# Reworked start of the fused last stage: a separate gather buffer for the second batch pair, and a new order in the first trips of the Pool, Vector and Tensor groups

A Trainium2 kernel in raw Bass, reviewed for correctness before it was run.

## The reference

~~~python
import numpy as np
import jax
import jax.numpy as jnp
def _softmax(x, axis=-1):
    return jax.nn.softmax(x, axis=axis)
def _gelu(x):
    return jax.nn.gelu(x, approximate=True)
def _silu(x):
    return jax.nn.silu(x)
def _sigmoid(x):
    return jax.nn.sigmoid(x)
def _layernorm(x, axis=-1, eps=1e-05):
    m = jnp.mean(x, axis=axis, keepdims=True)
    v = jnp.var(x, axis=axis, keepdims=True)
    return (x - m) / jnp.sqrt(v + eps)
def _scatter_add(tgt, idx, src, axis=0):
    return tgt.at[idx].add(src)
def _segment_sum(src, seg, n):
    return jax.ops.segment_sum(src, seg, n)
kernel_name = 'mk_seq_postln_d2_jaxref_r8_543aa2'
def setup_inputs(seed: int=0):
    np.random.seed(seed)
    _w = jnp.asarray
    def _L0_attn_setup():
        import jax, jax.numpy as jnp
        import numpy as np
        B, S, D = (4, 256, 128)
        def _gaussian_mask(seq_len, dtype):
            pos = jnp.arange(seq_len, dtype=dtype)
            center = seq_len / 2
            sigma = seq_len / 4
            m = jnp.exp(-0.5 * ((pos - center) / sigma) ** 2)
            return m[None, None, :]
        key = jax.random.key(seed)
        ks = jax.random.split(key, 9)
        sc = 1.0 / np.sqrt(D)
        return {'x': jax.random.normal(ks[0], (B, S, D), dtype=jnp.float32), 'Wq': jax.random.normal(ks[1], (D, D), dtype=jnp.float32) * sc, 'bq': jnp.zeros((D,), dtype=jnp.float32), 'Wk': jax.random.normal(ks[2], (D, D), dtype=jnp.float32) * sc, 'bk': jnp.zeros((D,), dtype=jnp.float32), 'Wv': jax.random.normal(ks[3], (D, D), dtype=jnp.float32) * sc, 'bv': jnp.zeros((D,), dtype=jnp.float32), 'Wo': jax.random.normal(ks[4], (D, D), dtype=jnp.float32) * sc, 'bo': jnp.zeros((D,), dtype=jnp.float32)}
    _L0_attn_in = _L0_attn_setup()
    def _L0_ffn_setup():
        import jax, jax.numpy as jnp
        import numpy as np
        B, S, H, F, E, K = (4, 256, 128, 448, 8, 2)
        CAP_FACTOR = 1.25
        def _moe_forward(hidden_states, gate_w, w1, w2, w3):
            b, s, h = hidden_states.shape
            dtype = hidden_states.dtype
            x = hidden_states.reshape(-1, h)
            router_logits = x @ gate_w.T
            expert_weights = jax.nn.softmax(router_logits.astype(jnp.float32), axis=1)
            _, selected_experts = jax.lax.top_k(expert_weights, K)
            top_k_idx = selected_experts.reshape(b, s, K)
            probs = expert_weights.reshape(b, s, E)
            capacity = int(s * K / E * CAP_FACTOR)
            expert_mask = jax.nn.one_hot(top_k_idx, E, dtype=jnp.int32)
            mask_fused = expert_mask.reshape(b, s * K, E)
            count_fused = jnp.cumsum(mask_fused, axis=1)
            count = count_fused.reshape(b, s, K, E)
            trunc_mask = expert_mask * (count <= capacity).astype(jnp.int32)
            combined_mask = trunc_mask.sum(axis=2)
            masked_probs = probs * combined_mask
            pos_fused = mask_fused * count_fused
            pos = pos_fused.reshape(b, s, K, E)
            combined_pos = pos.sum(axis=2) * combined_mask
            pos_in_cap = jax.nn.one_hot(combined_pos, capacity + 1, dtype=jnp.int32)
            combine_mask = masked_probs[..., None] * pos_in_cap
            combine_mask = combine_mask[..., 1:].astype(dtype)
            dispatch_mask = (combine_mask != 0).astype(dtype)
            dispatch = jnp.einsum('bsm,bsec->ebcm', hidden_states, dispatch_mask)
            h1 = jnp.einsum('ebcm,emh->ebch', dispatch, w1)
            h3 = jnp.einsum('ebcm,emh->ebch', dispatch, w3)
            expert_out = jnp.einsum('ebch,ehm->ebcm', jax.nn.silu(h1) * h3, w2)
            final = jnp.einsum('ebcm,bsec->bsm', expert_out, combine_mask)
            return final
        key = jax.random.key(seed)
        k1, k2, k3, k4, k5 = jax.random.split(key, 5)
        s_h = 1.0 / np.sqrt(H)
        s_f = 1.0 / np.sqrt(F)
        return {'hidden_states': jax.random.normal(k1, (B, S, H), dtype=jnp.float32), 'gate_w': jax.random.normal(k2, (E, H), dtype=jnp.float32) * s_h, 'w1': jax.random.normal(k3, (E, H, F), dtype=jnp.float32) * s_h, 'w2': jax.random.normal(k4, (E, F, H), dtype=jnp.float32) * s_f, 'w3': jax.random.normal(k5, (E, H, F), dtype=jnp.float32) * s_h}
    _L0_ffn_in = _L0_ffn_setup()
    def _L1_attn_setup():
        import jax, jax.numpy as jnp
        import numpy as np
        DIM = 128
        SQRT_DIM = float(np.sqrt(DIM))
        key = jax.random.key(seed)
        inputs = jax.random.normal(key, (512, 4, DIM), dtype=jnp.float32)
        return {'inputs': inputs}
    _L1_attn_in = _L1_attn_setup()
    def _L1_ffn_setup():
        import jax, jax.numpy as jnp
        import numpy as np
        D_MODEL, D_FF, RANK = (128, 512, 32)
        B, S = (4, 512)
        key = jax.random.key(seed)
        ks = jax.random.split(key, 7)
        return {'x': jax.random.normal(ks[0], (B, S, D_MODEL), dtype=jnp.float32), 'U1': jax.random.normal(ks[1], (D_MODEL, RANK), dtype=jnp.float32) * 0.02, 'V1': jax.random.normal(ks[2], (RANK, D_FF), dtype=jnp.float32) * 0.02, 'b1': jnp.zeros((D_FF,), dtype=jnp.float32), 'U2': jax.random.normal(ks[3], (D_FF, RANK), dtype=jnp.float32) * 0.02, 'V2': jax.random.normal(ks[4], (RANK, D_MODEL), dtype=jnp.float32) * 0.02, 'b2': jnp.zeros((D_MODEL,), dtype=jnp.float32)}
    _L1_ffn_in = _L1_ffn_setup()
    _d = {'L0_attn_x': _L0_attn_in['x'], 'L0_attn_Wq': _L0_attn_in['Wq'], 'L0_attn_bq': _L0_attn_in['bq'], 'L0_attn_Wk': _L0_attn_in['Wk'], 'L0_attn_bk': _L0_attn_in['bk'], 'L0_attn_Wv': _L0_attn_in['Wv'], 'L0_attn_bv': _L0_attn_in['bv'], 'L0_attn_Wo': _L0_attn_in['Wo'], 'L0_attn_bo': _L0_attn_in['bo'], 'L0_ffn_gate_w': _L0_ffn_in['gate_w'], 'L0_ffn_w1': _L0_ffn_in['w1'], 'L0_ffn_w2': _L0_ffn_in['w2'], 'L0_ffn_w3': _L0_ffn_in['w3'], 'L1_ffn_U1': _L1_ffn_in['U1'], 'L1_ffn_V1': _L1_ffn_in['V1'], 'L1_ffn_b1': _L1_ffn_in['b1'], 'L1_ffn_U2': _L1_ffn_in['U2'], 'L1_ffn_V2': _L1_ffn_in['V2'], 'L1_ffn_b2': _L1_ffn_in['b2']}
    _x0 = _d['L0_attn_x']
    _d['L0_attn_x'] = jax.random.normal(jax.random.fold_in(jax.random.key(seed), 1), (4, 1024, 128), dtype=_x0.dtype)
    del _x0
    return _d
def reference(L0_attn_x, L0_attn_Wq, L0_attn_bq, L0_attn_Wk, L0_attn_bk, L0_attn_Wv, L0_attn_bv, L0_attn_Wo, L0_attn_bo, L0_ffn_gate_w, L0_ffn_w1, L0_ffn_w2, L0_ffn_w3, L1_ffn_U1, L1_ffn_V1, L1_ffn_b1, L1_ffn_U2, L1_ffn_V2, L1_ffn_b2):
    def _L0_attn_ref(x, Wq, bq, Wk, bk, Wv, bv, Wo, bo):
        import jax, jax.numpy as jnp
        import numpy as np
        B, S, D = (4, 256, 128)
        def _gaussian_mask(seq_len, dtype):
            pos = jnp.arange(seq_len, dtype=dtype)
            center = seq_len / 2
            sigma = seq_len / 4
            m = jnp.exp(-0.5 * ((pos - center) / sigma) ** 2)
            return m[None, None, :]
        d = x.shape[-1]
        Q = x @ Wq.T + bq
        K = x @ Wk.T + bk
        V = x @ Wv.T + bv
        scores = jnp.einsum('bqd,bkd->bqk', Q, K) / jnp.sqrt(jnp.asarray(d, x.dtype))
        scores = scores * _gaussian_mask(x.shape[1], x.dtype)
        attn = jax.nn.softmax(scores, axis=-1)
        out = jnp.einsum('bqk,bkd->bqd', attn, V)
        return out @ Wo.T + bo
    def _L0_ffn_ref(hidden_states, gate_w, w1, w2, w3):
        import jax, jax.numpy as jnp
        import numpy as np
        B, S, H, F, E, K = (4, 256, 128, 448, 8, 2)
        CAP_FACTOR = 1.25
        def _moe_forward(hidden_states, gate_w, w1, w2, w3):
            b, s, h = hidden_states.shape
            dtype = hidden_states.dtype
            x = hidden_states.reshape(-1, h)
            router_logits = x @ gate_w.T
            expert_weights = jax.nn.softmax(router_logits.astype(jnp.float32), axis=1)
            _, selected_experts = jax.lax.top_k(expert_weights, K)
            top_k_idx = selected_experts.reshape(b, s, K)
            probs = expert_weights.reshape(b, s, E)
            capacity = int(s * K / E * CAP_FACTOR)
            expert_mask = jax.nn.one_hot(top_k_idx, E, dtype=jnp.int32)
            mask_fused = expert_mask.reshape(b, s * K, E)
            count_fused = jnp.cumsum(mask_fused, axis=1)
            count = count_fused.reshape(b, s, K, E)
            trunc_mask = expert_mask * (count <= capacity).astype(jnp.int32)
            combined_mask = trunc_mask.sum(axis=2)
            masked_probs = probs * combined_mask
            pos_fused = mask_fused * count_fused
            pos = pos_fused.reshape(b, s, K, E)
            combined_pos = pos.sum(axis=2) * combined_mask
            pos_in_cap = jax.nn.one_hot(combined_pos, capacity + 1, dtype=jnp.int32)
            combine_mask = masked_probs[..., None] * pos_in_cap
            combine_mask = combine_mask[..., 1:].astype(dtype)
            dispatch_mask = (combine_mask != 0).astype(dtype)
            dispatch = jnp.einsum('bsm,bsec->ebcm', hidden_states, dispatch_mask)
            h1 = jnp.einsum('ebcm,emh->ebch', dispatch, w1)
            h3 = jnp.einsum('ebcm,emh->ebch', dispatch, w3)
            expert_out = jnp.einsum('ebch,ehm->ebcm', jax.nn.silu(h1) * h3, w2)
            final = jnp.einsum('ebcm,bsec->bsm', expert_out, combine_mask)
            return final
        return _moe_forward(hidden_states, gate_w, w1, w2, w3)
    def _L1_attn_ref(inputs):
        import jax, jax.numpy as jnp
        import numpy as np
        DIM = 128
        SQRT_DIM = float(np.sqrt(DIM))
        x = jnp.transpose(inputs, (1, 0, 2))
        scores = jnp.einsum('bsd,btd->bst', x, x) / SQRT_DIM
        attn = jax.nn.softmax(scores, axis=-1)
        out = jnp.einsum('bst,btd->bsd', attn, x)
        return jnp.transpose(out, (1, 0, 2))
    def _L1_ffn_ref(x, U1, V1, b1, U2, V2, b2):
        import jax, jax.numpy as jnp
        import numpy as np
        D_MODEL, D_FF, RANK = (128, 512, 32)
        B, S = (4, 512)
        P = jnp.einsum('bsd,dr->bsr', x, U1)
        H = jax.nn.gelu(jnp.einsum('bsr,rf->bsf', P, V1) + b1)
        Q = jnp.einsum('bsf,fr->bsr', H, U2)
        return jnp.einsum('bsr,rd->bsd', Q, V2) + b2
    x = L0_attn_x
    x = _layernorm(x + _L0_attn_ref(x, L0_attn_Wq, L0_attn_bq, L0_attn_Wk, L0_attn_bk, L0_attn_Wv, L0_attn_bv, L0_attn_Wo, L0_attn_bo), axis=-1)
    x = _layernorm(x + _L0_ffn_ref(x, L0_ffn_gate_w, L0_ffn_w1, L0_ffn_w2, L0_ffn_w3), axis=-1)
    x = _layernorm(x + _L1_attn_ref(x), axis=-1)
    x = _layernorm(x + _L1_ffn_ref(x, L1_ffn_U1, L1_ffn_V1, L1_ffn_b1, L1_ffn_U2, L1_ffn_V2, L1_ffn_b2), axis=-1)
    return x
_drawn_inputs = setup_inputs
def setup_inputs(seed=0):
    import zlib
    import numpy as np
    out = dict(_drawn_inputs(seed))
    spreads = {'L0_attn_bq': (0.0, 0.606),
     'L0_attn_bk': (0.0, 2.0),
     'L0_attn_bv': (0.0, 0.1),
     'L0_attn_bo': (0.0, 0.1),
     'L1_ffn_b1': (0.0, 0.8),
     'L1_ffn_b2': (0.0, 0.306)}
    factors = {'L1_ffn_U1': 8.0, 'L1_ffn_V1': 8.0, 'L1_ffn_U2': 8.0, 'L1_ffn_V2': 8.0}
    for name, (base, spread) in spreads.items():
        noise = np.random.default_rng([zlib.crc32(name.encode()), seed]).standard_normal(out[name].shape)
        drawn = base * np.exp(spread * noise) if base else spread * noise
        out[name] = jnp.asarray(drawn.astype(out[name].dtype))
    for name, factor in factors.items():
        out[name] = (out[name] * factor).astype(out[name].dtype)
    return out
~~~

## The kernel before

This version passed the check below.

Parts that the change does not touch are left out, as marked.

~~~python
from contextlib import ExitStack
import numpy as np
import concourse.bass as bass
from concourse import mybir
F32 = mybir.dt.float32
F32R = mybir.dt.float32r
U32 = mybir.dt.uint32
ALU = mybir.AluOpType
ACT = mybir.ActivationFunctionType
AX = mybir.AxisListType
P = 128
B, S, D = 4, 1024, 128
E, K, F = 8, 2, 448
CAP = int(S * K / E * 1.25)
DFF, RANK = 512, 32
EPS = 1e-5
T = S // P
NT = B * T
PAIRS = B // 2
SLOTS = 2 * CAP
Q = SLOTS // P
J = PAIRS * E
ROWS = J * SLOTS
FT = F - 3 * P
HALF = SLOTS // 2
NU = 8
SUB = 32
NJ = P // SUB
FC = DFF // P
C_ID, C_TRI, C_ONE, C_BLK = 0, P, 2 * P, 3 * P
C_BASE = 4 * P
C_TRASH = C_BASE + B * K * T
C_IOTA = C_TRASH + B * K * T
C_END = C_IOTA + E
class Steps:
    def __init__(self, eng, sem):
        self.eng, self.sem, self.n = eng, sem, 0
    def add(self, ins):
        ins.then_inc(self.sem, 1)
        self.n += 1
    def wait(self, back=0):
# ... lines 42 to 46 left out
def live(n, count=T):
    return not isinstance(n, int) or 0 <= n < count
def after_first(n):
    return not isinstance(n, int) or n > 0
ORDER = (0, 1, 2, 6, 3, 4, 7, 5)
FULL = tuple(sum(o < 6 for o in ORDER[:k + 1]) for k in range(len(ORDER)))
def unit_bank(k):
    return (2, 4, 0)[k % 3]
def build(nc, xT, x, wqT, wkT, wv, woT, bq, bk, bv, bo, gateT, w13, w2, u1T, v1, u2T, v2, b1, b2, consts, gmask, out):
    ctx = ExitStack()
    with ctx:
        def sb(name, shape, dt=F32):
            return ctx.enter_context(nc.sbuf_tensor(name, shape, dt))
        def sem(name):
            return ctx.enter_context(nc.semaphore(name))
        x_slots = nc.dram_tensor("x_slots", (ROWS + NT * P * K, D), F32, kind="Internal").ap()
        y_slots = nc.dram_tensor("y_slots", (ROWS, D), F32, kind="Internal").ap()
# ... lines 64 to 82 left out
        mhalf = sb("mhalf", [P, T])
        xT_s, xn_s, xb_s = sb("xT_s", [P, S]), sb("xn_s", [P, T, D]), sb("xb_s", [P, T, D])
        KT, V = sb("KT", [P, S]), sb("V", [P, T, D])
        QTh, QTl, KTh, KTl = (sb(n, [P, S], F32R) for n in ("QTh", "QTl", "KTh", "KTl"))
        prob = sb("prob", [P, 2, S])
        PT = sb("PT", [P, T, P])
# ... lines 89 to 96 left out
        lsum, linv, pr = sb("lsum", [P, T]), sb("linv", [P, T]), sb("pr", [P, T, E])
        top, tix = sb("top", [P, T, E]), sb("tix", [P, T, E], U32)
        tixf = sb("tixf", [P, K, T])
        oh = sb("oh", [P, K, T, E])
# ... lines 101 to 105 left out
        row_g, row_d = sb("row_g", [P, K * T]), sb("row_d", [P, K * T])
        row_s, row_t = sb("row_s", [P, K * T]), sb("row_t", [P, K * T])
        sidx = sb("sidx", [P, K * T], U32)
        gidx = sb("gidx", [P, B, K * T], U32)
        wts = sb("wts", [P, B, K * T])
        Xn = sb("Xn", [P, 2, Q * D])
        XTh, XTl = sb("XTh", [P, 2, SLOTS], F32R), sb("XTl", [P, 2, SLOTS], F32R)
        w13_s = sb("w13_s", [P, 2, 2 * F])
        w13h, w13l = sb("w13h", [P, 2, 2 * F], F32R), sb("w13l", [P, 2, 2 * F], F32R)
        w2_s = sb("w2_s", [P, 2, 4, D])
        sil = sb("sil", [P, 3, HALF])
        G = sb("G", [P, 2, 4, SLOTS])
        Ys = sb("Ys", [P, 2, Q * D])
        gi_s, wt_s = sb("gi_s", [P, 2 * K], U32), sb("wt_s", [P, 2 * K])
        GA = sb("GA", [P, 2 * K, D])
        mr2, nb2 = sb("mr2", [P, B]), sb("nb2", [P, B])
        x2 = sb("x2", [P, B, D])
        st2, mv2, ve2, rs2 = sb("st2", [P, B, 6]), sb("mv2", [P, B, 2]), sb("ve2", [P, B]), sb("rs2", [P, B])
        x2T = sb("x2T", [P, NJ, B * SUB])
        xv = sb("xv", [P, NJ, D + 1])
        inv3 = sb("inv3", [P, NJ])
        p3, pm3 = sb("p3", [P, NJ, P]), sb("pm3", [P, NJ, P])
        h3 = sb("h3", [P, NJ, D])
        st3, mv3, ve3, rs3 = sb("st3", [P, NJ, 6]), sb("mv3", [P, NJ, 2]), sb("ve3", [P, NJ]), sb("rs3", [P, NJ])
        x3, x3b = sb("x3", [P, NJ, D]), sb("x3b", [P, 2, NJ, D])
        x3T = sb("x3T", [P, NJ * P])
        H = prob[:, :, :].rearrange("p h (c n) -> p (h c) n", n=NJ * P)
        h4 = sb("h4", [P, NJ, D])
        st4, mv4, ve4, rs4 = sb("st4", [P, NJ, 6]), sb("mv4", [P, NJ, 2]), sb("ve4", [P, NJ]), sb("rs4", [P, NJ])
        x4 = sb("x4", [P, NJ, D])
        PS = ctx.enter_context(nc.psum_tensor("PS", [P, 8, 512], F32))
        s_ldw = sem("s_ldw")
        s_ldb = sem("s_ldb")
        s_ldv = sem("s_ldv")
        s_ld0 = sem("s_ld0")
        s_ld1 = sem("s_ld1")
        s_xT = sem("s_xT")
        s_xn = sem("s_xn")
        s_zero = sem("s_zero")
        s_x1all = sem("s_x1all")
        s_Xn = [sem("s_Xn0"), sem("s_Xn1")]
        s_w13 = [sem("s_w130"), sem("s_w131")]
        s_w = [sem("s_w0"), sem("s_w1")]
        s_yst = [sem("s_yst0"), sem("s_yst1")]
        s_out = sem("s_out")
        s_init = sem("s_init")
        s_xb = sem("s_xb")
        s_rs1 = sem("s_rs1")
        s_sc = sem("s_sc")
        s_pool = sem("s_pool")
        s_ga = sem("s_ga")
        s_rs2, s_rs3, s_rs4 = sem("s_rs2"), sem("s_rs3"), sem("s_rs4")
        s_prep_mm = sem("s_prep_mm")
        s_prep_ev = sem("s_prep_ev")
        s_bvw = sem("s_bvw")
        s_k_mm, s_q_mm, s_v_mm = sem("s_k_mm"), sem("s_q_mm"), sem("s_v_mm")
        s_k_ev = sem("s_k_ev")
        s_kh, s_kl = sem("s_kh"), sem("s_kl")
        s_qh, s_ql = sem("s_qh"), sem("s_ql")
        s_v_ev = sem("s_v_ev")
        s_s = sem("s_s")
        s_max = sem("s_max")
        s_exp = sem("s_exp")
        s_t = sem("s_t")
        s_e = sem("s_e")
        s_pv = sem("s_pv")
        s_o = sem("s_o")
# ... lines 173 to 189 left out
        s_ye, s_ye1 = sem("s_ye"), sem("s_ye1")
        s_comb = sem("s_comb")
        s_nb2 = sem("s_nb2")
        s_var2, s_var3, s_var4 = sem("s_var2"), sem("s_var3"), sem("s_var4")
        s_x2 = sem("s_x2")
        s_x2T_mm, s_x2T_ev = sem("s_x2T_mm"), sem("s_x2T_ev")
        s_xv_mm, s_xv_ev = sem("s_xv_mm"), sem("s_xv_ev")
        s_s3 = sem("s_s3")
        s_p3 = sem("s_p3")
# ... lines 199 to 211 left out
        def _(sp):
            def load(dst, src, s):
                sp.dma_start(dst, src).then_inc(s, 16)
            load(xT_s[:, :], xT[:, 0:S], s_xT)
            load(wkT_s[:, :], wkT, s_ldw)
# ... lines 217 to 281 left out
            def output(g):
                sp.wait_ge(s_x4, g + 1)
                for b in range(B):
                    load(out[b, bass.ds(g * P, P), :].rearrange("(j s) d -> s j d", s=SUB),
                         x4[b * SUB:(b + 1) * SUB, :, :], s_out)
            with sp.Fori(0, T) as g:
                output(g)
            sp.wait_ge(s_out, 16 * B * T)
        @block.gpsimd
        def _(pool):
# ... lines 292 to 294 left out
            pool.memset(mhalf[:, :], -0.5).then_inc(s_init, 1)
            pool.memset(xv[:, :, D:D + 1], 1.0).then_inc(s_init, 1)
            pool.memset(both[:, 0:4, :], 0.0).then_inc(s_init, 1)
            pool.memset(upto[:, :, 0:4, :], 0.0).then_inc(s_init, 1)
            def x_plus_bias(b):
                if not isinstance(b, int) or b > 0:
                    pool.wait_ge(s_o, T * b)
                else:
                    pool.wait_ge(s_prep_ev, 2)
                pool.wait_ge(s_xn, 16 * b + 16)
                pool.tensor_tensor(xb_s[:, :, :], xn_s[:, :, :], beff[:, None, :].to_broadcast([P, T, D]),
                                   ALU.add).then_inc(s_xb, 1)
            def scatter(r):
# ... lines 308 to 310 left out
                for k in range(K):
                    for t in range(T):
                        pool.indirect_dma_start(x_slots[:, :], bass.IndirectOffsetOnAxis(ap=sidx[:, k * T + t:k * T + t + 1], axis=0),
                                                x1b[:, t, :], None).then_inc(s_sc, 16)
            def rstd1(b):
                pool.wait_ge(s_var1, b + 1)
                pool.tensor_tensor(rs1[:, :], ve1[:, :], mhalf[:, :], ALU.pow).then_inc(s_rs1, 1)
            pool.wait_ge(s_init, 6)
            x_plus_bias(0)
            rstd1(0)
            with pool.Fori(1, B) as b:
                x_plus_bias(b)
                scatter(b - 1)
                rstd1(b)
            scatter(B - 1)
            def gather_indices(pair, g):
                n = pair * T + g
                if after_first(n):
                    pool.wait_ge(s_comb, n)
                for src, dst in ((gidx, gi_s), (wts, wt_s)):
                    own.add(pool.tensor_copy(dst[:, :], src[:, 2 * pair:2 * pair + 2, :].rearrange("p b (k t) -> p (b k) t", k=K)[:, :, g]))
                own.close()
            def gather_rows(pair, i):
                pool.indirect_dma_start(GA[:, i, :], None, y_slots[0:(pair + 1) * E * SLOTS, :],
                                        bass.IndirectOffsetOnAxis(ap=gi_s[:, i:i + 1], axis=0)).then_inc(s_ga, 16)
            def rstd(n, var, s_var, r, s_rs):
                pool.wait_ge(s_var, n + 1)
                pool.tensor_tensor(r[:, :], var[:, :], mhalf[:, 0:NJ], ALU.pow).then_inc(s_rs, 1)
            for u in range(2):
                pool.wait_ge(s_yst[u], 16 * (E // 2))
            with pool.Fori(0, T) as g:
                gather_indices(0, g)
                for n in range(2 * K):
                    gather_rows(0, n)
            gather_indices(1, 0)
            for u in range(2):
                pool.wait_ge(s_yst[u], 16 * (J // 2))
            for n in range(2 * K):
                gather_rows(1, n)
            def group(g):
                if live(g - 1):
                    pool.wait_ge(s_x3, g)
                    if after_first(g - 1) and after_first(g - 2):
                        pool.wait_ge(s_h4, g - 2)
                    pool.tensor_tensor(x3b[:, bass.ds((g + 1) % 2, 1), :, :].rearrange("p o j d -> p (o j) d"), x3[:, :, :],
                                       b2_s[:, None, :].to_broadcast([P, NJ, D]), ALU.add).then_inc(s_x3b, 1)
                if live(g + 2):
                    gather_indices(1, g + 2)
                    gather_rows(1, 0)
                    gather_rows(1, 1)
                if live(g + 1):
                    rstd(g + 1, ve2, s_var2, rs2, s_rs2)
                    pool.wait_ge(s_rs2, g + 2)
                    own.add(pool.tensor_tensor(mr2[:, :], mv2[:, :, 0], rs2[:, :], ALU.mult))
                    own.close()
                    pool.tensor_tensor(nb2[:, :], zeros[:, 0:B], mr2[:, :], ALU.subtract).then_inc(s_nb2, 1)
                if live(g + 2):
                    gather_rows(1, 2)
                if live(g - 2):
                    rstd(g - 2, ve4, s_var4, rs4, s_rs4)
                if live(g + 2):
                    gather_rows(1, 3)
                if live(g):
                    rstd(g, ve3, s_var3, rs3, s_rs3)
            for g in range(-1, 2):
                group(g)
            with pool.Fori(2, T - 2) as g:
                group(g)
            for g in range(T - 2, T + 2):
                group(g)
        @block.scalar
        def _(act):
            def load_table(function):
                act.activation(warm[:, :], zeros[:, 0:1], function)
            def exps(g, t):
                act.wait_ge(s_max, g + 1)
# ... lines 387 to 394 left out
            def v_out(b, h):
                act.wait_ge(s_v_mm, 2 * b + h + 1)
                act.activation(V[:, 4 * h:4 * h + 4, :], PS[:, 6 + h, :].rearrange("p (t d) -> p t d", t=4), ACT.Copy).then_inc(s_v_ev, 1)
            def router_out(r, n, dst, cols):
                act.wait_ge(s_r_mm, 4 * r + n + 1)
                act.activation(dst, PS[:, 7, 0:cols], ACT.Copy).then_inc(s_r_ev, 1)
            def router_exp(r):
                act.wait_ge(s_lsh, r + 1)
                act.activation(lex[:, :, :], lsh[:, :, :], ACT.Exp).then_inc(s_lex, 1)
            def body(b, first=False, last=False, extra=lambda t: None):
                for t in range(T):
                    g = b * T + t
                    if t == 2 and not first:
                        router_exp(b - 1)
                    act.wait_ge(s_t, g + 1)
                    act.activation(PT[:, :, :].rearrange("p (h k) n -> p h (k n)", h=2), PS[:, 4:6, :], ACT.Copy).then_inc(s_e, 1)
                    if t < 2 and not first:
                        router_out(b - 1, t, x1T[:, t * 512:(t + 1) * 512], 512)
                    if t == 4 and not first:
# ... lines 414 to 429 left out
            for dst, src in ((bk_s, bk), (gm, gmask), (bq_s, bq)):
                act.dma_start(dst[:, :], src).then_inc(s_ldb, 16)
            act.wait_ge(s_init, 1)
            load_table(ACT.Exp)
# ... lines 434 to 445 left out
            def slots_T(j, u):
                act.wait_ge(s_XT_mm, j + 1)
                act.activation(XTh[:, u, 0:512], PS[:, 0, :], ACT.Copy)
                act.activation(XTh[:, u, 512:SLOTS], PS[:, 1, 0:SLOTS - 512], ACT.Copy).then_inc(s_XTh, 1)
            def w13_high(j, u, n):
                act.wait_ge(s_w13[u], 16 * (n + 1))
# ... lines 452 to 456 left out
            def results_out(j, u, stored):
# ... lines 458 to 460 left out
                act.activation(Ys[:, u, 512:Q * D], PS[:, 7, 0:Q * D - 512], ACT.Copy).then_inc(s_ye1, 1)
            def pass_(j, u, m, between=lambda k: None, late=lambda: None):
                for k in range(2, NU):
                    silu(j, k)
# ... lines 465 to 472 left out
                results_out(j, u, m)
            def ahead(t):
                if t == 5:
                    w13_high(0, 0, 0)
# ... lines 477 to 507 left out
            def gelu(g, c):
                act.wait_ge(s_f1, FC * g + c + 1)
                act.activation(H[:, c, :], PS[:, 5 + c % 2, :], ACT.Gelu_apprx_tanh, bias=b1_s[:, c:c + 1]).then_inc(s_gelu, 1)
            def copy_out(mm, n, dst, bank, ev):
                act.wait_ge(mm, n)
                act.activation(dst, PS[:, bank, :].rearrange("p (k n) -> p k n", k=4), ACT.Copy).then_inc(ev, 1)
            TURNS = ((0, 1), (2, ), (3, ), ())
            def ln2(g, b):
                if b == 0:
                    act.wait_ge(s_nb2, g + 1)
                ins = act.activation(x2[:, b, :], x1_all[:, bass.ds(b * T + g, 1), :].rearrange("p o d -> p (o d)"), ACT.Identity,
                                     bias=nb2[:, b:b + 1], scale=rs2[:, b:b + 1])
                if b == B - 1:
                    ins.then_inc(s_x2, 1)
            def group(g):
                if live(g):
                    if after_first(g):
                        act.wait_ge(s_h3, g)
                    act.wait_ge(s_s3, g + 1)
                    act.activation(p3[:, :, :], PS[:, 2, :].rearrange("p (j n) -> p j n", j=NJ), ACT.Exp, scale=float(D) ** -0.5).then_inc(s_p3, 1)
                    copy_out(s_xv_mm, g + 1, xv[:, :, 0:D], 1, s_xv_ev)
                if live(g - 1):
# ... lines 530 to 548 left out
        def _(dve):
            own = Steps(dve, s_own)
            def k_out(b):
                dve.wait_ge(s_k_mm, b + 1)
                dve.scalar_tensor_tensor(out=KT[:, :].rearrange("p (h n) -> p h n", h=2), in0=PS[:, 0:2, :],
                                         scalar=bk_s[:, 0:1], in1=gm[:, :].rearrange("p (h n) -> p h n", h=2),
                                         op0=ALU.add, op1=ALU.mult).then_inc(s_k_ev, 1)
            def k_low(b):
                dve.wait_ge(s_kh, b + 1)
# ... lines 558 to 563 left out
            def row_max(g, t):
                dve.wait_ge(s_s, g + 1)
                dve.tensor_reduce(nmax[:, t:t + 1], PS[:, 2 * (t % 2):2 * (t % 2) + 2, :], AX.XY, ALU.max, negate=True).then_inc(s_max, 1)
            def residual(g, t):
                dve.wait_ge(s_exp, g + 1)
# ... lines 569 to 571 left out
                dve.scalar_tensor_tensor(out=h1[:, t, :], in0=PS[:, 6, 0:D], scalar=rinv[:, t:t + 1],
                                         in1=xb_s[:, t, :], op0=ALU.mult, op1=ALU.add).then_inc(s_o, 1)
                dve.wait_ge(s_o, g + 1)
                own.add(dve.bn_stats(st1[:, t, :], h1[:, t, :]))
                own.wait()
                own.add(dve.bn_aggr(mv1[:, t, :], st1[:, t, :]))
            def var1(b):
                own.wait()
                dve.tensor_scalar(ve1[:, :], mv1[:, :, 1], EPS, None, ALU.add).then_inc(s_var1, 1)
            def ln1(b, first=False):
                dve.wait_ge(s_rs1, b + 1)
                if not first:
                    dve.wait_ge(s_sc, 16 * K * T * b)
                    dve.wait_ge(s_x1all, 16 * b)
                for t in range(T):
                    ins = dve.tensor_scalar(x1b[:, t, :], h1[:, t, :], mv1[:, t, 0:1], rs1[:, t:t + 1], ALU.subtract, ALU.mult)
                ins.then_inc(s_x1, 1)
            def router_shift(r):
                dve.wait_ge(s_r_ev, 4 * r + 3)
                own.add(dve.tensor_reduce(lmx[:, :], lg[:, :, :], AX.X, ALU.max))
                own.wait()
                dve.tensor_tensor(lsh[:, :, :], lg[:, :, :], lmx[:, :, None].to_broadcast([P, T, E]), ALU.subtract).then_inc(s_lsh, 1)
            def router_top(r):
                dve.wait_ge(s_lex, r + 1)
# ... lines 596 to 625 left out
            def router_rows(r):
# ... lines 627 to 638 left out
                dve.tensor_tensor(sidx[:, :], row_t[:, :], trash_tab[:, r, :], ALU.add).then_inc(s_idx, 1)
            def body(b, first=False, last=False, extra=lambda t: None):
                for t in range(T):
                    g = b * T + t
# ... lines 643 to 669 left out
            dve.wait_ge(s_ldv, 16 * 4)
            dve.tensor_copy(bv_wide[:, :], bv_s[:, 0:1].to_broadcast([P, P])).then_inc(s_bvw, 1)
            dve.wait_ge(s_ldb, 16 * 3)
            k_out(0)
# ... lines 674 to 686 left out
            dve.wait_ge(s_ld0, 16 * 4)
            body(0, first=True)
            with dve.Fori(1, B - 1) as b:
                body(b)
            def gated(j, u, k):
                dve.wait_ge(s_sil, NU * j + k + 1)
                c, h = ORDER[k] // 2, ORDER[k] % 2
                if c < 3:
                    dve.wait_ge(s_h, 6 * j + FULL[k])
                if c < 3:
                    dve.tensor_tensor(G[:, u, c, h * HALF:(h + 1) * HALF], sil[:, k % 3, :], PS[:, unit_bank(k) + 1, 0:HALF],
                                      ALU.mult).then_inc(s_g, 1)
                else:
                    dve.tensor_tensor(G[0:FT, u, c, h * HALF:(h + 1) * HALF], sil[0:FT, k % 3, :], PS[FT:2 * FT, unit_bank(k), 0:HALF],
                                      ALU.mult).then_inc(s_g, 1)
            def combine(pair, g):
                n = pair * T + g
                dve.wait_ge(s_ga, 16 * 2 * K * (n + 1))
                for k in range(K):
                    for b in range(2):
                        h = x1_all[:, bass.ds((2 * pair + b) * T + g, 1), :].rearrange("p o d -> p (o d)")
                        if k:
                            own.wait(back=1 - b)
                        ins = dve.scalar_tensor_tensor(out=h, in0=GA[:, K * b + k, :], scalar=wt_s[:, K * b + k:K * b + k + 1], in1=h,
                                                       op0=ALU.mult, op1=ALU.add)
                        if k == 0:
                            own.add(ins)
                ins.then_inc(s_comb, 1)
            def w13_low(j, u):
                dve.wait_ge(s_wh, j + 1)
                dve.tensor_tensor(w13l[:, u, :], w13_s[:, u, :], w13h[:, u, :].bitcast(F32), ALU.subtract).then_inc(s_wl, 1)
            def slots_low(j, u):
                dve.wait_ge(s_XTh, j + 1)
                dve.tensor_tensor(XTl[:, u, 0:512], PS[:, 0, :], XTh[:, u, 0:512].bitcast(F32), ALU.subtract)
                dve.tensor_tensor(XTl[:, u, 512:SLOTS], PS[:, 1, 0:SLOTS - 512], XTh[:, u, 512:SLOTS].bitcast(F32), ALU.subtract).then_inc(s_XTl, 1)
            def pass_(j, u, stored, between=lambda k: None, late=lambda: None):
                for k in range(2, NU):
                    gated(j, u, k)
                    between(k)
# ... lines 726 to 732 left out
                dve.wait_ge(s_y, j + 1)
                if after_first(stored):
                    dve.wait_ge(s_yst[u], 16 * stored)
                dve.tensor_copy(Ys[:, u, 0:512], PS[:, 6, :]).then_inc(s_ye, 1)
# ... lines 737 to 743 left out
            def router_late():
                router_shift(B - 1)
            def ahead(t):
                if t == 6:
                    w13_low(0, 0)
                    slots_low(0, 0)
                if t == 7:
                    w13_low(1, 1)
                    slots_low(1, 1)
                    gated(0, 0, 0)
            body(B - 1, last=True, extra=ahead)
            gated(0, 0, 1)
            pass_(0, 0, 0, late=ln1_late)
# ... lines 757 to 759 left out
            own.close()
            with dve.Fori(2, E // 2) as i:
                pass_(2 * i, 0, i)
                pass_(2 * i + 1, 1, i)
            dve.wait_ge(s_x1all, 16 * B)
            def pass_and_combine(i, u):
                pass_(2 * i + u, u, i, late=lambda: combine(0, 2 * (i - E // 2) + u))
            with dve.Fori(E // 2, J // 2 - 1) as i:
                pass_and_combine(i, 0)
                pass_and_combine(i, 1)
                own.close()
            pass_and_combine(J // 2 - 1, 0)
            pass_and_combine(J // 2 - 1, 1)
            own.close()
            def stats(h, st, mv, ve, s_var):
                for j in range(NJ):
                    own.add(dve.bn_stats(st[:, j, :], h(j)))
                for j in range(NJ):
                    own.wait(back=NJ - 1)
                    own.add(dve.bn_aggr(mv[:, j, :], st[:, j, :]))
                own.wait()
                dve.tensor_scalar(ve[:, :], mv[:, :, 1], EPS, None, ALU.add).then_inc(s_var, 1)
            def normal(h, mv, rs, xo, s_x):
                for j in range(NJ):
                    ins = dve.tensor_scalar(xo[:, j, :], h[:, j, :], mv[:, j, 0:1], rs[:, j:j + 1], ALU.subtract, ALU.mult)
                ins.then_inc(s_x, 1)
            def group(g):
                if live(g - 1):
                    dve.wait_ge(s_rs3, g)
                    if after_first(g - 1):
                        dve.wait_ge(s_x3b, g - 1)
                    normal(h3, mv3, rs3, x3, s_x3)
                if live(g + 1):
                    combine(1, g + 1)
                if live(g):
                    dve.wait_ge(s_p3, g + 1)
                    dve.tensor_tensor(pm3[:, :, :], p3[:, :, :], blockmask[:, None, :].to_broadcast([P, NJ, P]), ALU.mult).then_inc(s_pm3, 1)
                if live(g + 1):
                    dve.wait_ge(s_comb, T + g + 2)
                    stats(lambda b: x1_all[:, bass.ds(b * T + g + 1, 1), :].rearrange("p o d -> p (o d)"), st2, mv2, ve2, s_var2)
                if live(g - 2):
                    dve.wait_ge(s_f2, g - 1)
                    if after_first(g - 2):
                        dve.wait_ge(s_x4, g - 2)
                    dve.wait_ge(s_x3b, g - 1)
                    dve.tensor_tensor(h4[:, :, :], PS[:, 7, :].rearrange("p (j d) -> p j d", j=NJ),
                                      x3b[:, bass.ds(g % 2, 1), :, :].rearrange("p o j d -> p (o j) d"), ALU.add).then_inc(s_h4, 1)
                    dve.wait_ge(s_h4, g - 1)
                    stats(lambda j: h4[:, j, :], st4, mv4, ve4, s_var4)
                if live(g):
                    dve.wait_ge(s_pv3, g + 1)
                    own.add(dve.reciprocal(inv3[:, :].rearrange("p (h j) -> p h j", h=2), PS[:, 3:5, 0:2 * (D + 1)].rearrange("p h (j n) -> p h j n", j=2)[:, :, :, D]))
                    own.wait()
                    for j in range(NJ):
                        ins = dve.scalar_tensor_tensor(out=h3[:, j, :], in0=PS[:, 3 + j // 2, (j % 2) * (D + 1):(j % 2) * (D + 1) + D],
                                                       scalar=inv3[:, j:j + 1], in1=xv[:, j, 0:D], op0=ALU.mult, op1=ALU.add)
                    ins.then_inc(s_h3, 1)
                    dve.wait_ge(s_h3, g + 1)
                    stats(lambda j: h3[:, j, :], st3, mv3, ve3, s_var3)
                if live(g - 2):
                    dve.wait_ge(s_rs4, g - 1)
                    if after_first(g - 2):
                        dve.wait_ge(s_out, 16 * B * (g - 2))
                    normal(h4, mv4, rs4, x4, s_x4)
                own.close()
            for g in range(-1, 2):
                group(g)
            with dve.Fori(2, T - 1) as g:
                group(g)
            for g in range(T - 1, T + 2):
                group(g)
        @block.tensor
        def _(pe):
            def k_mm(b):
                pe.wait_ge(s_xT, 16 * (b + 1))
                for h in range(2):
                    mm = pe.matmul(PS[:, h, :], wkT_s[:, :], xT_s[:, h * 512:(h + 1) * 512], start=True, stop=True)
                mm.then_inc(s_k_mm, 1)
            def q_mm(b):
                for h in range(2):
                    pe.matmul(PS[:, 2 + h, :], wqT_s[:, :], xT_s[:, h * 512:(h + 1) * 512], start=True, stop=True).then_inc(s_q_mm, 1)
            def v_mm(b):
                for h in range(2):
# ... lines 843 to 875 left out
            def router_count(r):
                pe.wait_ge(s_both, r + 1)
                pe.matmul(PS[:, 7, 0:T * E], tri, both[:, 4:, :].rearrange("p t e -> p (t e)"), start=True, stop=False)
                pe.matmul(PS[:, 7, E:T * E], ones, upto[:, 0, 4:-1, :].rearrange("p t e -> p (t e)"), start=False, stop=True).then_inc(s_r_mm, 1)
            def body(b, first=False, last=False, extra=lambda t: None):
                for t in range(T):
                    g = b * T + t
# ... lines 883 to 919 left out
            pe.wait_ge(s_ldv, 16 * 4)
            pe.matmul(PS[:, 6, 0:D], wv_s[:, :], woT_s[:, :], start=True, stop=True).then_inc(s_prep_mm, 1)
            pe.wait_ge(s_bvw, 1)
            pe.matmul(PS[:, 7, 0:D], bv_wide[:, :], woT_s[:, :], start=True, stop=True).then_inc(s_prep_mm, 1)
            q_mm(0)
            pe.wait_ge(s_prep_ev, 2)
# ... lines 926 to 928 left out
            pe.wait_ge(s_v_ev, 2)
            pe.matmul(PS[:, 6, :], u1T_s[:, :], v1_s[:, :], start=True, stop=True).then_inc(s_prep_mm, 1)
            for c in range(FC):
                mm = pe.matmul(PS[:, 7, c * D:(c + 1) * D], u2T_s[:, c * P:(c + 1) * P], v2_s[:, :], start=True, stop=True)
# ... lines 933 to 938 left out
            def slots_T(j, u, n):
# ... lines 940 to 942 left out
                mm.then_inc(s_XT_mm, 1)
            def unit(j, u, k, n, first=False):
                if k == 0:
                    pe.wait_ge(s_XTl, j + 1)
# ... lines 947 to 964 left out
                if c < 3:
                    product(bank + 1, 4 + c).then_inc(s_h, 1)
            def down(j, u, n, first=False):
                pe.wait_ge(s_w[u], 32 * (n + 1))
                pe.wait_ge(s_g, NU * (j + 1))
# ... lines 970 to 977 left out
                mm.then_inc(s_y, 1)
            def pass_(j, u, n, first=False, between=lambda k: None, routed=0):
                m = n + (1 if u else 0)
                for k in range(2, NU):
# ... lines 982 to 991 left out
                down(j, u, n, first)
            def ahead(t):
                if t == 6:
                    slots_T(0, 0, 0)
                if t == 7:
                    pe.wait_ge(s_XTl, 1)
                    slots_T(1, 1, 0)
                    unit(0, 0, 0, 0, first=True)
            def router_parts(k):
                if k in (3, 5):
# ... lines 1002 to 1005 left out
            def router_counts(k):
                if k == 7:
                    pe.wait_ge(s_ye1, 3)
                    router_count(B - 1)
            body(B - 1, last=True, extra=ahead)
            pe.wait_ge(s_e, B * T)
            unit(0, 0, 1, 0, first=True)
            pass_(0, 0, 0, first=True)
            pass_(1, 1, 0, between=router_parts, routed=4 * B - 1)
            pass_(2, 0, 1)
            pass_(3, 1, 1, between=router_counts, routed=4 * B)
            with pe.Fori(2, J // 2 - 1) as i:
                pass_(2 * i, 0, i)
                pass_(2 * i + 1, 1, i)
            pass_(J - 2, 0, J // 2 - 1)
            pass_(J - 1, 1, J // 2 - 1)
            def ffn_up(g, c):
                if c == 0:
                    pe.wait_ge(s_x3T_ev, g + 1)
                if c >= 2:
                    pe.wait_ge(s_gelu, FC * g + c - 1)
                pe.matmul(PS[:, 5 + c % 2, :], f1_s[:, c * P:(c + 1) * P], x3T[:, :], start=True, stop=True).then_inc(s_f1, 1)
            def ffn_down(g, h):
                if h == 0:
                    pe.wait_ge(s_gelu, FC * g + FC)
                    if after_first(g):
                        pe.wait_ge(s_h4, g)
                for j in (2 * h, 2 * h + 1):
                    for c in range(FC):
                        mm = pe.matmul(PS[:, 7, j * D:(j + 1) * D], H[:, c, j * P:(j + 1) * P], f2_s[:, c, :], start=(c == 0), stop=(c == FC - 1))
                if h:
                    mm.then_inc(s_f2, 1)
            def group(g):
                if live(g - 2):
                    ffn_down(g - 2, 0)
                if live(g):
                    pe.wait_ge(s_x2T_ev, g + 1)
                    for j in range(NJ):
                        mm = pe.transpose(PS[:, 1, j * P:(j + 1) * P], x2T[:, j, :], ident)
                    mm.then_inc(s_xv_mm, 1)
                    for j in range(NJ):
                        mm = pe.matmul(PS[:, 2, j * P:(j + 1) * P], x2T[:, j, :], x2T[:, j, :], start=True, stop=True)
                    mm.then_inc(s_s3, 1)
                if live(g - 2):
                    ffn_down(g - 2, 1)
                if live(g - 1):
                    pe.wait_ge(s_x3, g)
                    for j in range(NJ):
                        mm = pe.transpose(PS[:, 0, j * P:(j + 1) * P], x3[:, j, :], ident)
                    mm.then_inc(s_x3T_mm, 1)
                if live(g):
                    pe.wait_ge(s_pm3, g + 1)
                    pe.wait_ge(s_xv_ev, g + 1)
                    for j in range(NJ):
                        mm = pe.matmul(PS[:, 3 + j // 2, (j % 2) * (D + 1):(j % 2 + 1) * (D + 1)], pm3[:, j, :], xv[:, j, :], start=True, stop=True)
                    mm.then_inc(s_pv3, 1)
                if live(g - 1):
                    for c in range(FC):
                        ffn_up(g - 1, c)
                if live(g + 1):
                    pe.wait_ge(s_x2, g + 2)
                    for b in range(B):
                        mm = pe.transpose(PS[:, 0, b * P:(b + 1) * P], x2[:, b, :], ident)
                    mm.then_inc(s_x2T_mm, 1)
            for g in range(-1, 2):
                group(g)
            with pe.Fori(2, T - 1) as g:
                group(g)
            for g in range(T - 1, T + 2):
                group(g)
def tables():
    c = np.zeros((P, C_END), np.float32)
    i = np.arange(P)
    c[:, C_ID:C_ID + P] = np.eye(P)
    c[:, C_TRI:C_TRI + P] = i[:, None] <= i[None, :]
    c[:, C_ONE:C_ONE + P] = 1
    c[:, C_BLK:C_BLK + P] = i[:, None] % SUB == i[None, :] % SUB
    b, k, t = np.meshgrid(np.arange(B), np.arange(K), np.arange(T), indexing="ij")
    c[:, C_BASE:C_TRASH] = ((b // 2) * E * SLOTS + (b % 2) * CAP - 1).reshape(1, -1)
    c[:, C_TRASH:C_IOTA] = ROWS + ((b * K + k) * T + t).reshape(1, -1) * P + i[:, None]
    c[:, C_IOTA:C_END] = np.arange(E)
    s = np.arange(S, dtype=np.float32)
    g = np.exp(np.float32(-0.5) * ((s - np.float32(S / 2)) / np.float32(S / 4)) ** 2) / np.sqrt(np.float32(D))
    return c, np.ascontiguousarray(np.broadcast_to(g.astype(np.float32)[None, :], (P, S)))
def kernel(**inputs):
    import concourse.bacc as _bacc
    from concourse.bass_utils import run_bass_kernel_spmd as _run
    def a(name):
        return np.asarray(inputs[name])
# ... lines 1095 to 1097 left out
    laid = {
# ... lines 1099 to 1102 left out
        "gateT": a("L0_ffn_gate_w").T,
        "w13": np.concatenate([w1, w3[:, :, 3 * P:], w3[:, :, :3 * P]], axis=2),
        "w2": a("L0_ffn_w2"),
        "u1T": a("L1_ffn_U1").T, "v1": a("L1_ffn_V1"), "u2T": a("L1_ffn_U2").T, "v2": a("L1_ffn_V2"),
# ... lines 1107 to 1111 left out
    for name, v in laid.items():
        v = np.ascontiguousarray(v)
        arrays[f"in_{name}"] = v
        args.append(nc.dram_tensor(f"in_{name}", v.shape, mybir.dt.from_np(v.dtype), kind="ExternalInput").ap())
    args.append(nc.dram_tensor("out_0", (B, S, D), F32, kind="ExternalOutput").ap())
# ... lines 1117 to 1120 left out
~~~

## The change

The change shortens the hand-over from the expert passes to the last two layers. Rows for the second pair's tile 0 are gathered into a buffer of their own (`GA0`, `gi0_s`, `wt0_s`, `s_ga0`), so tile 1 can be gathered into `GA` at the same time instead of after the first combine. In the first trip the statistics of tile 1 run before the masking of tile 0, and the attention product of tile 0 moves behind the transposes of tile 1, so tile 1's normalisation starts sooner. `x4` moves into the idle `xn_s` to pay for the new buffer.

~~~diff
--- before.py
+++ after.py
@@ -117,8 +117,9 @@
         G = sb("G", [P, 2, 4, SLOTS])
         Ys = sb("Ys", [P, 2, Q * D])
         gi_s, wt_s = sb("gi_s", [P, 2 * K], U32), sb("wt_s", [P, 2 * K])
         GA = sb("GA", [P, 2 * K, D])
+        gi0_s, wt0_s, GA0 = sb("gi0_s", [P, 2 * K], U32), sb("wt0_s", [P, 2 * K]), sb("GA0", [P, 2 * K, D])
         mr2, nb2 = sb("mr2", [P, B]), sb("nb2", [P, B])
         x2 = sb("x2", [P, B, D])
         st2, mv2, ve2, rs2 = sb("st2", [P, B, 6]), sb("mv2", [P, B, 2]), sb("ve2", [P, B]), sb("rs2", [P, B])
         x2T = sb("x2T", [P, NJ, B * SUB])
@@ -131,9 +132,9 @@
         x3T = sb("x3T", [P, NJ * P])
         H = prob[:, :, :].rearrange("p h (c n) -> p (h c) n", n=NJ * P)
         h4 = sb("h4", [P, NJ, D])
         st4, mv4, ve4, rs4 = sb("st4", [P, NJ, 6]), sb("mv4", [P, NJ, 2]), sb("ve4", [P, NJ]), sb("rs4", [P, NJ])
-        x4 = sb("x4", [P, NJ, D])
+        x4 = xn_s[:, 0:NJ, :]
         PS = ctx.enter_context(nc.psum_tensor("PS", [P, 8, 512], F32))
         s_ldw = sem("s_ldw")
         s_ldb = sem("s_ldb")
         s_ldv = sem("s_ldv")
@@ -153,8 +154,9 @@
         s_rs1 = sem("s_rs1")
         s_sc = sem("s_sc")
         s_pool = sem("s_pool")
         s_ga = sem("s_ga")
+        s_ga0 = sem("s_ga0")
         s_rs2, s_rs3, s_rs4 = sem("s_rs2"), sem("s_rs3"), sem("s_rs4")
         s_prep_mm = sem("s_prep_mm")
         s_prep_ev = sem("s_prep_ev")
         s_bvw = sem("s_bvw")
@@ -322,30 +324,36 @@
                 x_plus_bias(b)
                 scatter(b - 1)
                 rstd1(b)
             scatter(B - 1)
-            def gather_indices(pair, g):
-                n = pair * T + g
-                if after_first(n):
-                    pool.wait_ge(s_comb, n)
-                for src, dst in ((gidx, gi_s), (wts, wt_s)):
+            def gather_indices(pair, g, gi, wt):
+                for src, dst in ((gidx, gi), (wts, wt)):
                     own.add(pool.tensor_copy(dst[:, :], src[:, 2 * pair:2 * pair + 2, :].rearrange("p b (k t) -> p (b k) t", k=K)[:, :, g]))
                 own.close()
-            def gather_rows(pair, i):
-                pool.indirect_dma_start(GA[:, i, :], None, y_slots[0:(pair + 1) * E * SLOTS, :],
-                                        bass.IndirectOffsetOnAxis(ap=gi_s[:, i:i + 1], axis=0)).then_inc(s_ga, 16)
+            def gather_rows(pair, i, gi=gi_s, rows=GA, s=s_ga):
+                pool.indirect_dma_start(rows[:, i, :], None, y_slots[0:(pair + 1) * E * SLOTS, :],
+                                        bass.IndirectOffsetOnAxis(ap=gi[:, i:i + 1], axis=0)).then_inc(s, 16)
             def rstd(n, var, s_var, r, s_rs):
                 pool.wait_ge(s_var, n + 1)
                 pool.tensor_tensor(r[:, :], var[:, :], mhalf[:, 0:NJ], ALU.pow).then_inc(s_rs, 1)
             for u in range(2):
                 pool.wait_ge(s_yst[u], 16 * (E // 2))
-            with pool.Fori(0, T) as g:
-                gather_indices(0, g)
+            def first_pair(g):
+                if after_first(g):
+                    pool.wait_ge(s_comb, g)
+                gather_indices(0, g, gi_s, wt_s)
                 for n in range(2 * K):
                     gather_rows(0, n)
-            gather_indices(1, 0)
+            first_pair(0)
+            with pool.Fori(1, T) as g:
+                first_pair(g)
+            gather_indices(1, 0, gi0_s, wt0_s)
+            pool.wait_ge(s_comb, T)
+            gather_indices(1, 1, gi_s, wt_s)
             for u in range(2):
                 pool.wait_ge(s_yst[u], 16 * (J // 2))
+            for n in range(2 * K):
+                gather_rows(1, n, gi0_s, GA0, s_ga0)
             for n in range(2 * K):
                 gather_rows(1, n)
             def group(g):
                 if live(g - 1):
@@ -353,23 +361,25 @@
                     if after_first(g - 1) and after_first(g - 2):
                         pool.wait_ge(s_h4, g - 2)
                     pool.tensor_tensor(x3b[:, bass.ds((g + 1) % 2, 1), :, :].rearrange("p o j d -> p (o j) d"), x3[:, :, :],
                                        b2_s[:, None, :].to_broadcast([P, NJ, D]), ALU.add).then_inc(s_x3b, 1)
-                if live(g + 2):
-                    gather_indices(1, g + 2)
+                ahead = live(g + 2) and live(g)
+                if ahead:
+                    pool.wait_ge(s_comb, T + g + 2)
+                    gather_indices(1, g + 2, gi_s, wt_s)
                     gather_rows(1, 0)
                     gather_rows(1, 1)
                 if live(g + 1):
                     rstd(g + 1, ve2, s_var2, rs2, s_rs2)
                     pool.wait_ge(s_rs2, g + 2)
                     own.add(pool.tensor_tensor(mr2[:, :], mv2[:, :, 0], rs2[:, :], ALU.mult))
                     own.close()
                     pool.tensor_tensor(nb2[:, :], zeros[:, 0:B], mr2[:, :], ALU.subtract).then_inc(s_nb2, 1)
-                if live(g + 2):
+                if ahead:
                     gather_rows(1, 2)
                 if live(g - 2):
                     rstd(g - 2, ve4, s_var4, rs4, s_rs4)
-                if live(g + 2):
+                if ahead:
                     gather_rows(1, 3)
                 if live(g):
                     rstd(g, ve3, s_var3, rs3, s_rs3)
             for g in range(-1, 2):
@@ -698,17 +708,19 @@
                                       ALU.mult).then_inc(s_g, 1)
                 else:
                     dve.tensor_tensor(G[0:FT, u, c, h * HALF:(h + 1) * HALF], sil[0:FT, k % 3, :], PS[FT:2 * FT, unit_bank(k), 0:HALF],
                                       ALU.mult).then_inc(s_g, 1)
-            def combine(pair, g):
-                n = pair * T + g
-                dve.wait_ge(s_ga, 16 * 2 * K * (n + 1))
+            def combine(pair, g, rows=GA, wt=wt_s, apart=False):
+                if apart:
+                    dve.wait_ge(s_ga0, 16 * 2 * K)
+                else:
+                    dve.wait_ge(s_ga, 16 * 2 * K * (pair * (T - 1) + g + 1))
                 for k in range(K):
                     for b in range(2):
                         h = x1_all[:, bass.ds((2 * pair + b) * T + g, 1), :].rearrange("p o d -> p (o d)")
                         if k:
                             own.wait(back=1 - b)
-                        ins = dve.scalar_tensor_tensor(out=h, in0=GA[:, K * b + k, :], scalar=wt_s[:, K * b + k:K * b + k + 1], in1=h,
+                        ins = dve.scalar_tensor_tensor(out=h, in0=rows[:, K * b + k, :], scalar=wt[:, K * b + k:K * b + k + 1], in1=h,
                                                        op0=ALU.mult, op1=ALU.add)
                         if k == 0:
                             own.add(ins)
                 ins.then_inc(s_comb, 1)
@@ -782,22 +794,31 @@
             def normal(h, mv, rs, xo, s_x):
                 for j in range(NJ):
                     ins = dve.tensor_scalar(xo[:, j, :], h[:, j, :], mv[:, j, 0:1], rs[:, j:j + 1], ALU.subtract, ALU.mult)
                 ins.then_inc(s_x, 1)
+            def masked(g):
+                dve.wait_ge(s_p3, g + 1)
+                dve.tensor_tensor(pm3[:, :, :], p3[:, :, :], blockmask[:, None, :].to_broadcast([P, NJ, P]), ALU.mult).then_inc(s_pm3, 1)
             def group(g):
                 if live(g - 1):
                     dve.wait_ge(s_rs3, g)
                     if after_first(g - 1):
                         dve.wait_ge(s_x3b, g - 1)
                     normal(h3, mv3, rs3, x3, s_x3)
                 if live(g + 1):
-                    combine(1, g + 1)
-                if live(g):
-                    dve.wait_ge(s_p3, g + 1)
-                    dve.tensor_tensor(pm3[:, :, :], p3[:, :, :], blockmask[:, None, :].to_broadcast([P, NJ, P]), ALU.mult).then_inc(s_pm3, 1)
+                    if after_first(g + 1):
+                        combine(1, g + 1)
+                    else:
+                        combine(1, 0, GA0, wt0_s, apart=True)
+                if live(g) and after_first(g):
+                    masked(g)
                 if live(g + 1):
                     dve.wait_ge(s_comb, T + g + 2)
+                    if after_first(g + 1):
+                        dve.wait_ge(s_nb2, g + 1)
                     stats(lambda b: x1_all[:, bass.ds(b * T + g + 1, 1), :].rearrange("p o d -> p (o d)"), st2, mv2, ve2, s_var2)
+                if live(g) and not after_first(g):
+                    masked(g)
                 if live(g - 2):
                     dve.wait_ge(s_f2, g - 1)
                     if after_first(g - 2):
                         dve.wait_ge(s_x4, g - 2)
@@ -1034,8 +1055,14 @@
                     for c in range(FC):
                         mm = pe.matmul(PS[:, 7, j * D:(j + 1) * D], H[:, c, j * P:(j + 1) * P], f2_s[:, c, :], start=(c == 0), stop=(c == FC - 1))
                 if h:
                     mm.then_inc(s_f2, 1)
+            def attend(g):
+                pe.wait_ge(s_pm3, g + 1)
+                pe.wait_ge(s_xv_ev, g + 1)
+                for j in range(NJ):
+                    mm = pe.matmul(PS[:, 3 + j // 2, (j % 2) * (D + 1):(j % 2 + 1) * (D + 1)], pm3[:, j, :], xv[:, j, :], start=True, stop=True)
+                mm.then_inc(s_pv3, 1)
             def group(g):
                 if live(g - 2):
                     ffn_down(g - 2, 0)
                 if live(g):
@@ -1052,22 +1079,20 @@
                     pe.wait_ge(s_x3, g)
                     for j in range(NJ):
                         mm = pe.transpose(PS[:, 0, j * P:(j + 1) * P], x3[:, j, :], ident)
                     mm.then_inc(s_x3T_mm, 1)
-                if live(g):
-                    pe.wait_ge(s_pm3, g + 1)
-                    pe.wait_ge(s_xv_ev, g + 1)
-                    for j in range(NJ):
-                        mm = pe.matmul(PS[:, 3 + j // 2, (j % 2) * (D + 1):(j % 2 + 1) * (D + 1)], pm3[:, j, :], xv[:, j, :], start=True, stop=True)
-                    mm.then_inc(s_pv3, 1)
+                if live(g) and after_first(g):
+                    attend(g)
                 if live(g - 1):
                     for c in range(FC):
                         ffn_up(g - 1, c)
                 if live(g + 1):
                     pe.wait_ge(s_x2, g + 2)
                     for b in range(B):
                         mm = pe.transpose(PS[:, 0, b * P:(b + 1) * P], x2[:, b, :], ident)
                     mm.then_inc(s_x2T_mm, 1)
+                if live(g) and not after_first(g):
+                    attend(g)
             for g in range(-1, 2):
                 group(g)
             with pe.Fori(2, T - 1) as g:
                 group(g)
~~~

## The check

The check is the build for the chip, then a run in the instruction-level simulator with its race detector on. The run must end, and the outputs must be finite and agree with the reference within bounds. The ways it can end:

A. it passes
B. a data race: two accesses to the same memory (SBUF, PSUM or DRAM) that nothing orders, a PSUM bank conflict among them
C. a semaphore race: a wait that different increments can meet, or an increment or clear that is not ordered with a wait and can change what the wait sees
D. deadlock or hang: instructions wait on each other for ever, whether the build finds the cycle, the simulator stops, or the run times out
E. NaN or inf turns up in an output or on the way
F. wrong values: finite, but they differ from the reference by more than the check allows
G. a read of memory that was never written or still holds another tile's data, or an access out of bounds
H. the build refuses the kernel: no space, an operand or instruction that the hardware rules do not allow, or a check of the builder such as low-precision accumulation
I. the chip stops the program with an error

## The review, before the run

**Gather counts.** Pair 0 adds 8·64 = 512 to `s_ga`. Tile (1,1) brings it to 576, and `combine(1, 1)` waits for 64·(7+1+1) = 576. Each later tile adds 64, matching `pair * (T - 1) + g + 1`. `s_ga0` gets 64 and is waited for at 64. The two tiles in flight together do not share a semaphore. Safe.

**Reuse of `gi_s`, `wt_s`, `GA`.** `first_pair(g)` waits `s_comb >= g`. The tile (1,1) indices follow `pool.wait_ge(s_comb, T)`. In the groups, `pool.wait_ge(s_comb, T + g + 2)` precedes the overwrite. Each wait implies that the earlier gather landed and was combined. `gi0_s`, `wt0_s` and `GA0` are written once. `gidx` and `wts` of pair 1 are finished before any `s_comb` increment. Both gathers follow the full `s_yst` waits. Safe.

**`x4` in `xn_s`.** Pool's last read is `x_plus_bias(B - 1)`. DVE's first write of `x4` follows `dve.wait_ge(s_rs4, g - 1)`, a later Pool increment. Shapes agree, and `s_out` still guards reuse. Safe.

**Deadlock, trip 0.** PE now waits `s_x2 >= 2` before `attend(0)`. That needs `ln2(1)` on ACT, then `nb2` of tile 1 on Pool, then `s_var2 >= 2`. DVE reaches that increment before `masked(0)`. DVE then needs `s_p3 >= 1`, which ACT issues before `ln2(1)`. No cycle. In the steady trips the new `s_nb2 >= g + 1` wait is met by Pool's previous group.

**PSUM.** The tile 1 transposes into bank 0 follow `s_x2T_ev >= 1`, so ACT has drained tile 0. Banks 3 and 4 keep their `s_pv3` handshake. `xv` and `p3` are still held by `s_h3`. Safe.

**`mv2`, `ve2`.** `stats` for tile g+1 overwrites what Pool read for tile g. The new `dve.wait_ge(s_nb2, g + 1)` covers this, because `nb2` is issued after `mr2` and the `pow` have completed.

**`rs2`, `nb2`: the place that deserves the least trust.** Pool writes both, and ACT's `ln2` reads both as `bias=nb2[:, b:b + 1], scale=rs2[:, b:b + 1]`. Pool never waits for `s_x2`. Before it writes tile g+1's values, it waits for `s_var2 >= g + 2` (and, when gathering ahead, for `s_comb`).

In the old code that was enough. DVE ran `dve.wait_ge(s_p3, g + 1)` before `stats(g+1)`. `s_p3` comes from ACT's exponential, which lies behind `ln2(g)` in ACT's own stream. The old `s_var2` therefore carried "ACT has finished with `rs2` and `nb2`".

At g = 0 the new code moves `masked(0)` behind the statistics. The chain is now:
- Pool group(-1) writes `rs2` and `nb2` for tile 0 and sets `s_nb2` = 1.
- ACT starts four `ln2(0, b)` activations on `s_nb2 >= 1`.
- DVE group(0) runs `combine(1, 1)`, needing only DMA counts, passes the same `s_nb2 >= 1`, runs `stats` and sets `s_var2` = 2.
- Pool group(0) passes `s_comb >= 10` and `s_var2 >= 2`, then `rstd(1, ve2, ...)` overwrites `rs2`, and the subtraction overwrites `nb2`.

None of the waits in the Pool or DVE steps depends on an ACT increment after `ln2(0)`. `s_x2` is waited for by PE, and neither Pool nor DVE waits for a later PE or ACT result before the overwrite. The added `s_nb2` wait proves that Pool wrote the values, not that ACT read them.

Timing gives little margin. By the Trainium skill's ScalarE page, an activation of 128 elements with two pointer operands takes roughly 480 ns, so four take over 1.5 µs. The nine small Vector instructions of `stats` take a similar time. An ordering detector should report this even if the values come out right. From g = 1 on, `masked(g)` precedes `stats` again, so only the first trip is exposed.

**Space.** `GA0` and the old `x4` are both 2 KiB per partition. The net cost is two 16-byte tiles.

**Numerics.** The arithmetic is unchanged.

Chances: A 8%, B 83%, C 1%, D 2%, E 0.5%, F 2%, G 1%, H 2%, I 0.5%.

Forecast: B

## The result

The version failed with a data race.

~~~text
RaceCondition: Single-core race (core 0)
WRITE(rs2) without proper synchronization with prior op READ(rs2) which is Activation instruction #304, but this WRITE is only synchronized with Activation instructions through #302.
Prior Instruction I-1123 : ACT Activation wait:S[s_nb2]>=1 out=[dt.float32@x2_set:[[512, 128], [1, 128]]] in=[dt.float32@x1_all_set:[[4096, 128], [1, 128]], dt.float32@nb2_set:[[4, 128], [1, 1]], dt.float32@rs2_set:[[4, 128], [1, 1]], 0] func=ActivationFunctionType.Identity 
Current Instruction I-518 :  PL TensorTensor wait:S[s_var2]>=2 out=[dt.float32@rs2_set:[[4, 128], [1, 4]]] in=[dt.float32@ve2_set:[[4, 128], [1, 4]], dt.float32@mhalf_set:[[8, 128], [1, 4]]] op=AluOpType.pow  update:S[s_rs2]++1
~~~

## The repair

A later version passed the same check. Against the failing version:

~~~diff
--- before.py
+++ after.py
@@ -363,18 +363,20 @@
                     pool.tensor_tensor(x3b[:, bass.ds((g + 1) % 2, 1), :, :].rearrange("p o j d -> p (o j) d"), x3[:, :, :],
                                        b2_s[:, None, :].to_broadcast([P, NJ, D]), ALU.add).then_inc(s_x3b, 1)
                 ahead = live(g + 2) and live(g)
                 if ahead:
                     pool.wait_ge(s_comb, T + g + 2)
                     gather_indices(1, g + 2, gi_s, wt_s)
                     gather_rows(1, 0)
                     gather_rows(1, 1)
                 if live(g + 1):
+                    if after_first(g + 1):
+                        pool.wait_ge(s_x2, g + 1)
                     rstd(g + 1, ve2, s_var2, rs2, s_rs2)
                     pool.wait_ge(s_rs2, g + 2)
                     own.add(pool.tensor_tensor(mr2[:, :], mv2[:, :, 0], rs2[:, :], ALU.mult))
                     own.close()
                     pool.tensor_tensor(nb2[:, :], zeros[:, 0:B], mr2[:, :], ALU.subtract).then_inc(s_nb2, 1)
                 if ahead:
                     gather_rows(1, 2)
                 if live(g - 2):
                     rstd(g - 2, ve4, s_var4, rs4, s_rs4)
~~~

## Why

**The fault.** `rs2` and `nb2` are single buffers. Pool writes them for one tile at a time: `rstd(g + 1, ve2, s_var2, rs2, s_rs2)`, then the subtraction into `nb2`. ACT reads both in `ln2`: `bias=nb2[:, b:b + 1], scale=rs2[:, b:b + 1]`. Pool's overwrite for the next tile must therefore come after ACT's reads for the current one.

**What ordered them before.** No direct wait existed. The order came through DVE, which ran `dve.wait_ge(s_p3, g + 1)` ahead of the statistics that raise `s_var2` to g + 2. The printed lines show what `s_p3` carries:
- ACT's exponential waits for `s_s3` at g + 1.
- PE raises that `s_s3` in group(g).
- In group(g - 1), earlier in its stream, PE has passed `pe.wait_ge(s_x2, g + 1)` in the terms of group(g).
- `s_x2` is raised by the last of the four `ln2` activations of tile g.

So `s_var2 >= g + 2` also meant that ACT had finished with tile g's `rs2` and `nb2`.

**What the change removed.** In DVE's group(0), `masked(0)` now runs after the statistics of tile 1, under `if live(g) and not after_first(g):`. The events are then:
1. Pool group(-1) writes `rs2` and `nb2` for tile 0. `s_nb2` becomes 1.
2. ACT may start `ln2(0, 0)`, the instruction in the message with `wait:S[s_nb2]>=1`.
3. DVE group(0) runs `combine(1, 1)`, passes `s_comb >= 10` and `s_nb2 >= 1`, and runs the statistics. `s_var2` becomes 2.
4. Pool group(0) passes `s_comb >= 10` and `s_var2 >= 2`, and the `pow` overwrites all four columns of `rs2`.

No step from 2 to 4 obliges Pool to wait for ACT's reads. That is the message: the write with `wait:S[s_var2]>=2` is ordered with ACT only through #302, and the read is #304. The new `dve.wait_ge(s_nb2, g + 1)` protects `mv2` and `ve2`, which Pool reads. It says that `nb2` was written, not that ACT has read it.

From g = 1 on, `masked(g)` still precedes the statistics, so the old chain holds. Only the overwrite for tile 1 is exposed.

**The repair.** Two lines do it: `if after_first(g + 1):` and `pool.wait_ge(s_x2, g + 1)`, placed before `rstd`. In group(0) this waits for `s_x2 >= 1`, raised on the last `ln2` of tile 0. Since it stands before both the `pow` and the later subtraction, it covers `rs2` and `nb2` together. In later trips it states an order that `s_p3` already gave.

It adds no cycle by the printed waits. Tile g's `ln2` needs `s_nb2 >= g + 1`, which Pool raised in group(g - 1). This is a cure: it orders the writer after the reader. The reordering of `masked` stays. All other lines in the repair's diff are unchanged context.

**Not settled.** The message names only `rs2`. That `nb2` had the same gap is a reading of the code. Which activation #302 is cannot be told, because parts of ACT's program are left out. Whether the values would have come out wrong was not run.

## On a chip

By the code it could do harm: `ln2` of tile 0 might read tile 1's reciprocal deviation or shift, giving finite wrong values and no error. The Trainium skill's overview says engines are independent and ordered only by semaphores, so nothing in the chip would supply the missing order; how often the write would overtake the read is not shown.

## The review in hindsight

The review was right, on the buffer, the trip and the two instructions. The deciding step was to ask what the moved wait had carried besides its own data: "The old `s_var2` therefore carried "ACT has finished with `rs2` and `nb2`"." It then separated the new wait's meaning from the old one's: "proves that Pool wrote the values, not that ACT read them". The count `s_var2 >= 2` against `s_nb2 >= 1` is the pair in the tool's message.

One step was weaker than it needed to be. "which lies behind `ln2(g)` in ACT's own stream" rests on where `ln2` is called, and those lines are left out. The printed code gives the same order through PE: `pe.wait_ge(s_x2, g + 2)` in one group stands before the `s_s3` increment of the next, and the exponential waits for `s_s3`.

## What to carry to other kernels

When a wait is moved past an instruction that signals another engine, list every order that signal passed on, not only the data the wait names. For each single buffer rewritten per tile, find the wait that proves the last read, and check it separately for unrolled first trips. A semaphore that the writer raises when it has written does not by itself show that the reader is done; check that the next write waits, directly or through other engines, for every instruction that reads the buffer.
